# A change to a kernel

A Trainium2 kernel in raw Bass. Each change is traced through the code before it is run; then its result is given, and at the end why.

## The inputs

From the reference program:

~~~python
kernel_name = 'mk_adaln_ffn_d4_seqx_r4_2f38bd'
~~~

The reference program's inputs, by name, type and shape:

~~~text
x: float32 [32, 64, 1024]
cond_128: float32 [32, 128]
fside_S_0: float32 [64]
L0_cond_W0: float32 [128, 128]
L0_cond_b0: float32 [128]
L0_cond_W1: float32 [128, 128]
L0_cond_b1: float32 [128]
L0_cond_W2: float32 [128, 8]
L0_cond_b2: float32 [8]
L0_cond_weight: float32 [8, 64, 64, 1]
L0_cond_bias_k: float32 [8, 64]
L0_ffn_route_w: float32 [8, 1024]
L0_ffn_A: float32 [8, 16, 1024]
L0_ffn_Bw: float32 [8, 1024, 16]
L1_cond_weight: float32 [64, 16, 9]
L1_cond_c_weight: float32 [64, 128]
L1_ffn_weight: float32 [1024, 1024]
L1_ffn_bias: float32 [1024]
L2_cond_weight: float32 [64, 16, 9]
L2_cond_c_weight: float32 [64, 128]
L2_ffn_base_w: float32 [1024, 1024]
L2_ffn_base_b: float32 [1024]
L2_ffn_A: float32 [64, 1024]
L2_ffn_B: float32 [16, 1024, 64]
L2_ffn_router_w: float32 [16, 1024]
L3_cond_W0: float32 [128, 128]
L3_cond_b0: float32 [128]
L3_cond_W1: float32 [128, 128]
L3_cond_b1: float32 [128]
L3_cond_W2: float32 [128, 8]
L3_cond_b2: float32 [8]
L3_cond_weight: float32 [8, 64, 64, 1]
L3_cond_bias_k: float32 [8, 64]
L3_ffn_gate_w: float32 [1024, 8]
L3_ffn_up_w: float32 [1024, 2048]
L3_ffn_down_w: float32 [2048, 1024]
L3_ffn_fc1_w: float32 [1024, 512]
L3_ffn_fc2_w: float32 [512, 1024]
L3_ffn_expert_w: float32 [512, 512]
L3_ffn_ln_gamma: float32 [1024]
L3_ffn_ln_beta: float32 [1024]
~~~

## The kernel

This version passes the check below. Parts that the changes do not touch are left out, as marked.

~~~python
from contextlib import ExitStack
import concourse.bass as bass
from concourse import mybir
F32 = mybir.dt.float32
F32R = mybir.dt.float32r
ALU = mybir.AluOpType
ACT = mybir.ActivationFunctionType
AX = mybir.AxisListType
P = 128
BATCH, CH, D = 32, 64, 1024
NT = BATCH * CH // P
KC = D // P
HALF = D // 2
# ... lines 14 to 25 left out
LN_EPS = 1e-5
BIG = 3.0e38
PACK = [("cT", BATCH), ("w0_0", P), ("w0_1", P), ("w1_0", P), ("w1_1", P), ("w2_0", NK), ("w2_1", NK), ("b0_0", 1), ("b0_1", 1),
        ("b1_0", 1), ("b1_1", 1), ("cw", 2 * CH)]
KR = BATCH + NK
SMALL = D
BF16, I32 = mybir.dt.bfloat16, mybir.dt.int32
PAIRS = 2 * NT * P
NEXP = PAIRS // P + E2 - 1
NGRP = -(-NEXP // 4)
RW = R2 + 1
LOWER, UPPER = 18368, 83904
TABLES = 161728
# ... lines 39 to 47 stand in the diff
        if at > origin:
            room.enter_context(nc.sbuf_tensor("below_" + name, [P, (at - origin) // 4], F32))
        return room.enter_context(nc.sbuf_tensor(name, shape, dt))
class Scope:
    def __init__(self, nc, ctx):
        self.nc, self.ctx, self.owned = nc, ctx, []
    def sb(self, name, shape, dt=F32):
        return self.ctx.enter_context(self.nc.sbuf_tensor(name, shape, dt))
    def split(self, name, shape):
        return self.sb(name + "_hi", shape, F32R), self.sb(name + "_lo", shape, F32R)
    def banks(self, name, n):
        return [self.ctx.enter_context(self.nc.psum_tensor(f"{name}{i}", [P, HALF], F32)) for i in range(n)]
    def semaphore(self, name):
# ... lines 61 to 81 left out
def split_small(dve, order, at, both, half, high, low):
    dve.tensor_scalar(high, both, 4097.0, None, ALU.mult).then_inc(order, 1)
    dve.wait_ge(order, at + 1)
    dve.tensor_tensor(low, high, both, ALU.subtract).then_inc(order, 1)
    dve.wait_ge(order, at + 2)
    dve.tensor_tensor(high, high, low, ALU.subtract).then_inc(order, 1)
    dve.wait_ge(order, at + 3)
    dve.tensor_tensor(low, both, high, ALU.subtract).then_inc(order, 1)
    dve.wait_ge(order, at + 4)
    return at + 4
def exact_quotients(dve, order, at, out, den, tmp, n):
# ... lines 93 to 101 left out
    at = split_small(dve, order, at + 3, both, n, high, low)
# ... lines 103 to 117 left out
    dve.tensor_tensor(out, q, r, ALU.subtract).then_inc(order, 1)
# ... lines 119 to 130 left out
def first_buffers(nc):
    def at(name, address, shape, dt=F32):
        return place(nc, UPPER, name, address, shape, dt)
# ... lines 134 to 146 left out
    names["xT"] = [at(f"xT{i}", address, [P, KC, P]) for i, address in enumerate((182208, 194496))]
    names["X"], names["Xs"] = [at(n, address, [P, 2 * GROUPS, P]) for n, address in (("X3", 194496), ("Xs3", 198592))]
# ... lines 149 to 152 left out
def phase_first(nc, K, A, SC):
    with ExitStack() as ctx:
# ... lines 155 to 172 left out
        po = s_.banks("po", 2)
        pv = s_.banks("pv", 2)
        in_mm, mid_mm = (pm, pv[0]), (po[0], po[1])
# ... lines 176 to 193 left out
        def _(sp):
# ... lines 195 to 210 left out
            for s in range(NT + 1):
                if s < NT:
                    sp.wait_ge(x1_made, 2 * (s + 1))
                    sp.dma_start(SC["x1"][s], x[:, s, :]).then_inc(x1_stored[s % 4], 16)
                    for c in SPLIT_AT.get(s, ()):
# ... lines 216 to 218 left out
                if t >= 0:
# ... lines 220 to 222 left out
                    elif t == XS - 1:
# ... lines 224 to 265 left out
        def _(pe):
# ... lines 267 to 339 left out
            for c in range(8):
                if c >= 2:
                    pe.wait_ge(agg_out, c - 1)
                pe.matmul(po[c % 2][0:2 * BATCH, :], attT[:], kern[:, c * HALF:(c + 1) * HALF], start=True, stop=True).then_inc(agg_mm, 1)
# ... lines 344 to 353 left out
            for s in range(NT + LAG0):
# ... lines 355 to 373 left out
                for c in SPLIT_AT.get(s, ()):
                    weight(c)
                if 0 <= s - 1 < NT:
# ... lines 377 to 379 left out
                    for i in range(2):
                        if s >= 2:
                            pe.wait_ge(x1_made, 2 * (s - 2) + i + 1)
                        pe.matmul(po[i][:], whT[:], wb[:, i * HALF:(i + 1) * HALF], start=True, stop=True).then_inc(o_mm, 1)
# ... lines 384 to 389 left out
        def _(act):
            def turned_x(t):
                for i in range(2):
# ... lines 393 to 395 left out
                    act.copy(xT[turning(t)][:, 4 * i:4 * i + 4, :], pt[i][:].rearrange("k (p o) -> k p o", p=4)).then_inc(xT_made, 1)
            def head_out(t):
# ... lines 398 to 400 left out
                act.copy(hp[:, t % SLOTS, :], ph[:, 0:P + E0]).then_inc(hp_made, 1)
# ... lines 402 to 420 left out
            act.copy(attT[:], pv[0][0:KR, 0:2 * BATCH]).then_inc(att_turned, 1)
            head_out(2)
            turned_x(3)
            for c in range(8):
                act.wait_ge(agg_mm, c + 1)
                act.copy(agg[:, c * HALF:(c + 1) * HALF], po[c % 2][0:2 * BATCH, :]).then_inc(agg_out, 1)
# ... lines 427 to 430 left out
            for s in range(NT + LAG0 - 1):
# ... lines 432 to 443 left out
                for c in SPLIT_AT.get(s, ()):
                    for i in range(2):
                        act.wait_ge(turned, 2 * c + i + 1)
                        act.copy(K["cbT"][:, 4 * i:4 * i + 4, c * P:(c + 1) * P],
                                 pt[i][:].rearrange("p (k o) -> p k o", k=4)).then_inc(taken, 1)
                if s < NT:
# ... lines 450 to 452 left out
                    act.copy(whT[:], pm[:, 2 * P:3 * P]).then_inc(whT_made, 1)
                t = {NT - 1: NT - 2, NT + 1: NT - 1}.get(s)
# ... lines 455 to 459 left out
        def _(dve):
# ... lines 461 to 471 left out
            def weight_round(c):
                dve.tensor_scalar(raw[:, c, :], raw[:, c, :], quo[:, c:c + 1], ROUND, ALU.mult, ALU.add).then_inc(w_step, 1)
                dve.wait_ge(w_step, W0 + QUOTS + c + 2)
                dve.tensor_scalar(raw[:, c, :], raw[:, c, :], ROUND, None, ALU.subtract).then_inc(rounded, 1)
# ... lines 476 to 495 left out
            dve.tensor_tensor(lg[:], lg[:], m2[:].unsqueeze(2).to_broadcast([BATCH, 2, NK]), ALU.subtract).then_inc(mlp_step, 1)
# ... lines 497 to 520 left out
            for s in range(NT + LAG0):
# ... lines 522 to 555 left out
                if 0 <= s - 1 < NT:
                    slot = x[:, s - 1, :]
                    for i in range(2):
                        dve.wait_ge(o_mm, 2 * (s - 1) + i + 1)
                        half = slice(i * HALF, (i + 1) * HALF)
                        dve.tensor_tensor(slot[:, half], po[i][:], slot[:, half], ALU.add).then_inc(x1_made, 1)
# ... lines 562 to 568 left out
        last = pe.matmul(cols, xs[:, b * GROUPS + g, :], taps[1][:, g, :], start=False, stop=True)
    return last
def load_windows(sp, dram, t, dst, sem, parts=range(KC)):
# ... lines 572 to 574 left out
def shift_windows(act, xs, x, sem):
    act.copy(xs[0:CH, :, 0:P - 1], x[0:CH, :, 1:P]).then_inc(sem, 1)
    act.copy(xs[CH:P, :, 1:P], x[CH:P, :, 0:P - 1]).then_inc(sem, 1)
# ... lines 578 to 629 left out
def phase_l1(nc, K, A, SC, s_, buf, ahead):
# ... lines 631 to 648 left out
    group_of = [g for g, (t0, n) in enumerate(GROUPED) for _ in range(n)]
# ... lines 650 to 710 left out
    def gpsimd(pool):
# ... lines 712 to 714 left out
        for s in range(NT):
            pool.wait_ge(x1_loaded[s % 2], 16 * (s // 2 + 1))
            pool.tensor_tensor(x1[:, s % 2, :], x1[:, s % 2, :], bias[:], ALU.add).then_inc(xb, 1)
            if s == NT - 1:
                ahead["y2_low"](pool)
            k = s - LATE
            if 0 <= k < KC:
                pool.wait_ge(base_rounded, k + 1)
                pool.wait_ge(z_lo, KC + k + 1)
                pool.tensor_tensor(base_lo[:, k, :], stage[:], base_hi[:, k, :].bitcast(F32), ALU.subtract).then_inc(base_rest, 1)
    def scalar(act):
        def high(t):
# ... lines 727 to 729 left out
            act.copy(z[t][0][:], y[:, t, :, :]).then_inc(z_hi, 1)
# ... lines 731 to 738 left out
        def latent_out(n):
# ... lines 740 to 742 left out
            act.copy(gout[:, n % 2, :], pg[n % 2][:]).then_inc(g_out, 1)
# ... lines 744 to 757 left out
        for s in range(NT):
# ... lines 759 to 783 left out
            if 0 <= k < KC:
                act.wait_ge(base_loaded, 16 * (k + 1))
                act.wait_ge(z_lo, k + 1)
                act.copy(base_hi[:, k, :], stage[:]).then_inc(base_rounded, 1)
# ... lines 788 to 791 left out
            if s == NT - 2:
                act.wait_ge(peaked, PEAKS * len(GROUPED))
                ahead["y2_high"](act)
            if s - LAG - 2 >= 0:
                ahead["router_out"](act, s - LAG - 2)
    def vector(dve):
# ... lines 798 to 830 left out
        def round_(t0, n):
            dve.wait_ge(scaled, t0 + n)
            for p in range(KC):
                part = y[:, t0:t0 + n, p, :]
                dve.tensor_scalar(part, part, shift[:, p:p + 1], shift[:, p:p + 1], ALU.add, ALU.subtract).then_inc(rounded, 1)
        def low(t):
# ... lines 837 to 840 left out
            dve.tensor_tensor(z[t][1][:], y[:, t, :, :], z[t][0][:].bitcast(F32), ALU.subtract).then_inc(z_lo, 1)
# ... lines 842 to 920 left out
    def tensor(pe):
# ... lines 922 to 937 left out
        def product(t, h):
            if t >= 1:
                pe.wait_ge(x2_part, 2 * (t - 1) + h + 1)
            for k in range(KC):
                last = split_product(pe, pf[h][:], [v[:, k, :] for v in z[t]],
                                     [K["cbT"][:, k, h * HALF:(h + 1) * HALF]], k == 0, k == KC - 1)
            last.then_inc(f_mm, 1)
        def latent(a, b):
            for unit in range(a, b):
                n, l = unit // NLAT, unit % NLAT
                k = LATENT[n]
                chunk, at = [(K["fcA"], 0), (K["fcB"], 4), (K["fcC"], 6)][0 if k < 4 else 1 if k < 6 else 2]
# ... lines 950 to 953 left out
                last = pe.matmul(pg[n % 2][:], chunk[:, l, (k - at) * P:(k - at + 1) * P], K["exp"][:, l, :],
# ... lines 955 to 1002 left out
def l2_buffers(nc, s_):
    def at(name, address, shape, dt=F32):
        return place(nc, UPPER, name, address, shape, dt)
    def both(name, address, shape, apart):
        return [at(f"{name}_{part}", address + i * apart, shape, F32R) for i, part in enumerate(("hi", "lo"))]
# ... lines 1008 to 1010 left out
    names["y2s"] = both("l2_y2s", 149440, [P, D], 4 * D)
# ... lines 1012 to 1015 left out
    names["below"], names["every"] = [at(n, TABLES + 3584 + 256 * i, [P, P], BF16) for i, n in enumerate(("ranks_below", "ranks_every"))]
    names["pos"] = at("pair_pos", TABLES + 3584, [P, 2 * NT], I32)
    names["G"], names["Gd"] = at("pair_rows", slot(8), [P, 3, 4, RW]), at("pair_twice", slot(7), [P, 2, 4, 2, R2])
    names["res"] = at("router_res", LAST, [P, NT, R2])
    names["brow_raw"], names["brow"] = at("l2_bias_raw", slot(4), [BR, D]), at("l2_bias", slot(4), [BR, D], F32R)
    names["bias_tmp"] = at("l2_bias_row", slot(3), [BR, D])
    names["val"] = at("pair_val", slot(9), [P, 2 * NT, RW])
    free = slot(9) + 8 * NT * RW
# ... lines 1024 to 1027 left out
        size = 1
        for n in shape[1:]:
            size *= n
        free += -(-size * (2 if dt == BF16 else 4) // 64) * 64
    assert free <= slot(13), free
    names["compare"] = at("route_compare", slot(9) + 8 * NT * RW, [P, 48, E2])
    names["prod"] = at("route_prod", slot(9) + 8 * NT * RW + 4 * NT * E2, [P, 2, NT, E2])
    free = 223168
    for name, n in (("m", NT), ("kmax", NT), ("m2", NT), ("e2", NT), ("z", NT), ("tot", NT), ("w", 2 * NT),
                    ("tiles", 2 * E2), ("scan1", 2 * E2), ("scan2", 2 * E2)):
        names[name] = at("route_" + name, free, [P, n])
        free += 4 * n
    assert free <= LAST, free
    names["expert_of"], names["ids"] = at("expert_of", 223168, [P, 48], I32), at("pair_ids", 223360, [P, 48], I32)
# ... lines 1042 to 1051 stand in the diff
    return names
def l3_low_buffers(nc):
    names, free = {}, LOWER
    names["dn"], names["hid"] = [[], []], []
    for v in range(2):
        for i in range(2):
            names["dn"][v].append([place(nc, LOWER, f"down{v}{i}_{part}", free + 4 * D * n, [P, D], F32R)
                                   for n, part in enumerate(("hi", "lo"))])
            free += 8 * D
    for v in range(2):
        names["hid"].append([place(nc, LOWER, f"hid{v}_{part}", free + 8 * D * n, [P, 2, NT // 2 * P], F32R)
                             for n, part in enumerate(("hi", "lo"))])
        free += 16 * D
    return names
def l3_buffers(nc, s_):
    def at(name, address, shape, dt=F32):
        return place(nc, UPPER, name, address, shape, dt)
    names = {}
    names["up"] = [[at(f"up{i}_{part}", address + 4 * D * n, [P, D], F32R) for n, part in enumerate(("hi", "lo"))]
                   for i, address in enumerate((149440, slot(2)))]
    names["raw"] = [at("raw0", 157632, [P, D]), at("raw1", slot(4), [P, D])]
    names["scratch"] = at("scratch", TABLES, [P, D])
    names["x3b"], names["act_f"] = at("l3_x3b", slot(0), [P, 2, D]), at("hidden", slot(5), [P, 2, HALF])
    names["acc"] = at("acc", slot(6), [P, NT // 2, D])
# ... lines 1076 to 1087 left out
def phase_l2(nc, K, A, SC, s_, buf, first, prior):
    B, B_raw, y2s, y2, war, blank, lg, below, every, pos, expert_of, ids, G, Gd, res, brow, brow_raw, bias_tmp, val, taken, pick = [buf[n] for n in (
        "B B_raw y2s y2 war blank lg below every pos expert_of ids G Gd res brow brow_raw bias_tmp val taken pick").split()]
    half_tmp, rT, eo, x3, d, mats, bias3, y3, y3h, y, y_raw, ea, tr, po = [buf[n] for n in (
        "half_tmp rT eo x3 d mats bias3 y3 y3h y y_raw ea tr po").split()]
    ge, key, lg2, ex, posf, steps, count, steps_int, pair_int, compare, prod = [buf[n] for n in (
        "ge key lg2 ex posf steps count steps_int pair_int compare prod").split()]
    m, kmax, m2, e2, z, tot, w, tiles, scan1, scan2 = [buf[n] for n in "m kmax m2 e2 z tot w tiles scan1 scan2".split()]
    base = K["l2_base"]
    mats_src = SC["mats"][1].rearrange("(t b) (i o) -> t b i o", b=2, i=CH)
    bias3_rows = SC["bias3"].rearrange("b o -> (b o)")
    ranks = tr[1]
    po = [po[0:2], po[2:4]]
# ... lines 1101 to 1106 stand in the diff
    G_loaded, B_loaded = s_.slot_sems("pair_loaded", 3), s_.slot_sems("l2_B_loaded", 4)
    (war_loaded, tables_step, blank_stored, r_mm, routed_out, y2_hi, y2_lo, base_mm, x3p_made, bias_zeroed, bias_loaded, bias_hi, bias_lo,
     ones_cut, gate_hi, gate_lo, ids_made, route, exps, rank_mm, val_stored, B_top, B_half, B_rest) = s_.sems(
        "l2_war_loaded route_tables blank_stored router_mm router_out y2_hi y2_lo base_mm x3_base l2_bias_zeroed l2_bias_loaded l2_bias_hi "
        "l2_bias_lo ones_cut gate_hi gate_lo pair_ids route_step exp_done rank_mm pairs_stored l2_B_top l2_B_half l2_B_rest")
    (row_ids, twice, tr_mm, r_hi, r_lo, eo_mm, eo_act, eo_dve, mats_zeroed, d_first, x3_made, y_mm, y3_made, y3_hi, y3_lo) = s_.sems(
        "row_ids pair_twice pair_turned rT_hi rT_lo expert_mm expert_out_act expert_out_dve mats3_zeroed delta_first x3_made y3_mm y3_made "
        "y3_hi y3_lo")
    def chunk(c):
        return slice(c * HALF, (c + 1) * HALF)
    def rows_of(g):
        return min(4, NEXP - 4 * g)
    def load_war(act):
        act.dma_start(war[:], A["l2_war"]).then_inc(war_loaded, 16)
    def load_first_y2(act):
        for c in range(2):
            act.dma_start(y2[:, chunk(c)], tile_of(SC["y2T"], 0)[:, chunk(c)]).then_inc(y_loaded[c], 16)
    def first_y2_high(act):
        for c in range(2):
            act.wait_ge(y_loaded[c], 16)
            act.copy(y2s[0][:, chunk(c)], y2[:, chunk(c)]).then_inc(y2_hi, 1)
    def first_y2_low(pool):
        for c in range(2):
            pool.wait_ge(y2_hi, c + 1)
            pool.tensor_tensor(y2s[1][:, chunk(c)], y2[:, chunk(c)], y2s[0][:, chunk(c)].bitcast(F32), ALU.subtract).then_inc(y2_lo, 1)
# ... lines 1132 to 1145 left out
        if t >= 2:
            pe.wait_ge(routed_out, 2 * (t - 1))
        for k in range(KC):
            last = pe.matmul(ea[t % 2][:, 0:R2 + E2], prior["y2"][:, t % 2, k, :], war[:, k, :], start=k == 0, stop=k == KC - 1)
        last.then_inc(r_mm, 1)
    def router_out(act, t):
        act.wait_ge(r_mm, t + 1)
        if t == 0:
            act.wait_ge(blank_stored, 16)
            for stored in K["g_stored"]:
                act.wait_ge(stored, 16 * KC // 2)
        act.copy(lg[:, t, :], ea[t % 2][:, R2:R2 + E2]).then_inc(routed_out, 1)
        act.copy(res[:, t, :], ea[t % 2][:, 0:R2]).then_inc(routed_out, 1)
# ... lines 1159 to 1164 stand in the diff
        def x3_in(t):
            if t >= 4:
                sp.wait_ge(x3_loaded[t % 4], 16 * (t // 4))
            sp.dma_start(x3[t][:], tile_of(SC["x2"], t)).then_inc(x3_loaded[t % 4], 16)
        def x3_again(t):
            old = X3_BEFORE[t]
            sp.wait_ge(x3b_stored[old % 4], 16 * (old // 4 + 1))
            sp.wait_ge(y_mm, 2 * (old + 1))
            x3_in(t)
        def y2_in(t, c):
            sp.wait_ge(prior["y2_stored"][t % 2], 16 * (t // 2 + 1))
            sp.wait_ge(y2_lo, 2 * (t - 1) + c + 1)
            sp.dma_start(y2[:, chunk(c)], tile_of(SC["y2T"], t)[:, chunk(c)]).then_inc(y_loaded[c], 16)
# ... lines 1178 to 1185 left out
        def deltas_in(t):
            if t >= 2:
                sp.wait_ge(x3_made, t - 1)
# ... lines 1189 to 1193 left out
        for row in (brow_raw[0:1, :], brow_raw[BR - 1:BR, :], bias_tmp[BR - 1:BR, :]):
            sp.dma_start(row, A["L2_ffn_base_b"].partition_broadcast(1)).then_inc(bias_loaded, 16)
        y2_in(1, 0)
        y2_in(1, 1)
        x3_in(0)
        prior["store_y2"](sp, NT - 2)
        sp.wait_ge(bias_lo, 1)
        x3_in(1)
        y2_in(2, 0)
# ... lines 1203 to 1207 left out
        x3_in(2)
        prior["store_y2"](sp, NT - 1)
        x3_in(3)
        B_in(1)
        sp.wait_ge(prior["conv_done"], 2 * (NT - 1))
        x3_in(4)
        y2_in(2, 1)
        B_in(2)
        x3_in(5)
        y2_in(3, 0)
        B_in(3)
        y2_in(3, 1)
        B_in(4)
        y2_in(4, 0)
        B_in(5)
        y2_in(4, 1)
        B_in(6)
        y2_in(5, 0)
        B_in(7)
        y2_in(5, 1)
        y2_in(6, 0)
        y2_in(6, 1)
        for stored in prior["y2_stored"]:
            sp.wait_ge(stored, 16 * NT // 2)
        sp.wait_ge(r_mm, NT)
        sp.wait_ge(val_stored, 16 * 2 * NT)
        for g in range(3):
            rows_in(g)
        sp.wait_ge(B_rest, E2)
        x3_in(6)
# ... lines 1238 to 1266 stand in the diff
        first["raw"](sp, 1)
    def gpsimd(pool):
        pool.wait_ge(prior["base_rest"], KC)
        pool.memset(brow_raw[:], 0.0).then_inc(bias_zeroed, 1)
        pool.wait_ge(prior["conv_done"], 2 * NT)
        pool.wait_ge(prior["y2_made"], 2 * NT)
        pool.iota(pair_int[:], [[P, 2 * NT]], base=0, channel_multiplier=1).then_inc(ids_made, 1)
        pool.iota(steps_int[:], [[1, 48]], base=0, channel_multiplier=0).then_inc(ids_made, 1)
        pool.wait_ge(ids_made, 2)
        pool.tensor_copy(val[:, :, R2], pair_int[:]).then_inc(ids_made, 1)
        pool.tensor_copy(steps[:], steps_int[:]).then_inc(ids_made, 1)
        pool.wait_ge(ids_made, 4)
        pool.wait_ge(blank_stored, 16)
# ... lines 1280 to 1287 left out
            pool.wait_ge(eo_dve, i + 1)
            pool.indirect_dma_start(SC["eo"], bass.IndirectOffsetOnAxis(ap=ids[:, i:i + 1], axis=0), eo[i % 4][:], None,
                                    bounds_check=PAIRS - 1, oob_is_err=False).then_inc(eo_stored[i % 4], 16)
        for s in range(9):
            for t in mixed_tiles(s):
                pool.wait_ge(x3_made, t + 1)
                pool.wait_ge(x3p_made, 2 * (t + 1))
                pool.dma_start(tile_of(SC["x3b"], t), x3[t][:]).then_inc(x3b_stored[t % 4], 16)
            for t in mixed_tiles(s):
                if t >= NT // 2:
                    n = t - NT // 2
                    pool.wait_ge(y3_hi, t + 1)
                    pool.dma_start(SC["y3"][0][:, :, n * P:(n + 1) * P],
# ... lines 1301 to 1307 stand in the diff
            act.wait_ge(base_mm, 2 * (t - 1) + c + 1)
            act.copy(y2s[0][:, chunk(c)], y2[:, chunk(c)]).then_inc(y2_hi, 1)
        def B_split(e):
            if e == 0:
                act.wait_ge(prior["y2_made"], 2 * NT)
            if e % 4 == 0:
                act.wait_ge(B_loaded[e // 4], 32)
            if e:
                act.wait_ge(B_rest, e)
            act.copy(half_tmp[R2:P, :], B_raw[R2:P, e, :]).then_inc(B_half, 1)
            act.copy(B[0:R2, e, :], B_raw[0:R2, e, :]).then_inc(B_top, 1)
        def pair_rows_twice(g):
            n = rows_of(g)
            act.wait_ge(G_loaded[g % 3], 16 * (g // 3 + 1))
            if g >= 2:
                act.wait_ge(tr_mm, g - 1)
            act.copy(Gd[:, g % 2, 0:n, :, :], G[:, g % 3, 0:n, 0:R2].unsqueeze(2).to_broadcast([P, n, 2, R2])).then_inc(twice, 1)
        def r_high(g):
            n = rows_of(g) * P
            act.wait_ge(tr_mm, g + 1)
            if g >= 2:
                act.wait_ge(eo_mm, 8 * (g - 1))
            act.copy(rT[g % 2][0][:, 0:n], tr[g % 2][:, 0:n]).then_inc(r_hi, 1)
        def expert_out(i):
            act.wait_ge(eo_mm, 2 * i + 1)
            if i >= 4:
                act.wait_ge(eo_stored[i % 4], 16 * (i // 4))
            act.copy(eo[i % 4][:, 0:HALF], out_banks[i % 2][0][:]).then_inc(eo_act, 1)
# ... lines 1336 to 1344 left out
        act.copy(K["gate_s"][:, :, 0, :], K["gate"][:]).then_inc(gate_hi, 1)
        act.copy(K["ones_r"][:], K["ones"][:]).then_inc(ones_cut, 1)
# ... lines 1347 to 1350 left out
        act.copy(brow[:], brow_raw[:]).then_inc(bias_hi, 1)
        prior["shift_tile"](act, NT - 1)
        y2_high(1, 0)
# ... lines 1354 to 1360 left out
        y2_high(1, 1)
        y2_high(2, 0)
        for n in range(8):
            B_split(2 * n)
            B_split(2 * n + 1)
            y2_high((n + 5) // 2, (n + 5) % 2)
        y2_high(6, 1)
        pair_rows_twice(0)
        pair_rows_twice(1)
        r_high(0)
        y2_high(7, 0)
        for g in range(NGRP):
            if g + 1 < NGRP:
                r_high(g + 1)
            for n in range(rows_of(g)):
# ... lines 1376 to 1391 stand in the diff
                    if t == NT // 2 - 1:
                        act.wait_ge(x3b_stored[1], 16 * 2)
                        act.wait_ge(x3b_stored[2], 16 * 2)
                    cols = slice(t * P, (t + 1) * P)
                    act.copy(y[0][:, :, cols], y_raw[:, :, cols]).then_inc(y3_hi, 1)
# ... lines 1397 to 1408 stand in the diff
    def vector(dve):
        def y2_low(t, c):
            dve.wait_ge(y2_hi, 2 * t + c + 1)
            dve.tensor_tensor(y2s[1][:, chunk(c)], y2[:, chunk(c)], y2s[0][:, chunk(c)].bitcast(F32), ALU.subtract).then_inc(y2_lo, 1)
# ... lines 1413 to 1422 stand in the diff
        def spread(small):
            return small.unsqueeze(2).to_broadcast([P, NT, E2])
        desc = K["desc"][:].unsqueeze(1).to_broadcast([P, NT, E2])
        pad, own = slice(0, E2), slice(E2, 2 * E2)
        def choose():
            dve.wait_ge(routed_out, 2 * NT)
            dve.memset(taken[:, NT, :], 0.0).then_inc(route, 1)
            dve.tensor_reduce(m[:].unsqueeze(2), lg[:], AX.X, ALU.max).then_inc(route, 1)
            dve.wait_ge(route, 2)
            dve.tensor_tensor(ge[:], lg[:], spread(m[:]), ALU.is_ge).then_inc(route, 1)
            dve.tensor_tensor(ex[:], lg[:], spread(m[:]), ALU.subtract).then_inc(route, 1)
            dve.wait_ge(route, 3)
            dve.tensor_tensor(key[:], ge[:], desc, ALU.mult).then_inc(route, 1)
# ... lines 1436 to 1445 left out
            dve.tensor_tensor(e2[:], m2[:], m[:], ALU.subtract).then_inc(route, 1)
# ... lines 1447 to 1473 left out
        def rank():
            for n, t in enumerate((tiles, scan1, scan2)):
# ... lines 1476 to 1479 left out
            dve.tensor_scalar(tiles[:, own], tiles[:, own], ROUND, ROUND, ALU.add, ALU.subtract).then_inc(route, 1)
# ... lines 1481 to 1489 left out
            dve.tensor_tensor(tiles[:, pad], scan2[:, own], tiles[:, own], ALU.subtract).then_inc(route, 1)
# ... lines 1491 to 1508 left out
            dve.tensor_scalar(expert_of[:], count[:], E2 - 1.0, float(D), ALU.min, ALU.mult).then_inc(route, 1)
        def row_numbers(g):
            n = rows_of(g)
            dve.wait_ge(G_loaded[g % 3], 16 * (g // 3 + 1))
            dve.tensor_copy(ids[:, 4 * g:4 * g + n], G[:, g % 3, 0:n, R2]).then_inc(row_ids, 1)
        def r_low(g):
            n = rows_of(g) * P
            dve.wait_ge(r_hi, g + 1)
            dve.tensor_tensor(rT[g % 2][1][:, 0:n], tr[g % 2][:, 0:n], rT[g % 2][0][:, 0:n].bitcast(F32), ALU.subtract).then_inc(r_lo, 1)
        def expert_out(i):
            dve.wait_ge(eo_mm, 2 * i + 2)
            if i >= 4:
                dve.wait_ge(eo_stored[i % 4], 16 * (i // 4))
# ... lines 1522 to 1531 stand in the diff
        def y3_out(t):
# ... lines 1533 to 1553 stand in the diff
        dve.tensor_tensor(K["gate_s"][:, :, 1, :], K["gate"][:], K["gate_s"][:, :, 0, :].bitcast(F32), ALU.subtract).then_inc(gate_lo, 1)
        dve.wait_ge(gate_lo, 1)
        dve.tensor_tensor(K["gate"][0:2 * EG, 0, :], K["ident"][0:2 * EG, 0:EG], K["ident"][0:2 * EG, EG:2 * EG], ALU.add).then_inc(gate_lo, 1)
        dve.wait_ge(gate_lo, 2)
        prior["conv_out"](dve, NT - 2)
        dve.wait_ge(bias_hi, 1)
        dve.tensor_tensor(brow[BR - 1:BR, :], bias_tmp[BR - 1:BR, :], brow[BR - 1:BR, :].bitcast(F32), ALU.subtract).then_inc(bias_lo, 1)
        y2_low(1, 0)
        prior["conv_out"](dve, NT - 1)
        choose()
        y2_low(1, 1)
        base_out(0)
        weigh()
        y2_low(2, 0)
# ... lines 1568 to 1571 left out
        y2_low(2, 1)
        base_out(1)
        experts_of_tiles()
        for n in range(1, 8):
            B_low(2 * n)
            B_low(2 * n + 1)
            y2_low((n + 5) // 2, (n + 5) % 2)
            if n % 2 == 0:
                base_out(n // 2 + 1)
        dve.memset(mats[:], 0.0).then_inc(mats_zeroed, 1)
        y2_low(6, 1)
        base_out(5)
        row_numbers(0)
        row_numbers(1)
        r_low(0)
        y2_low(7, 0)
        for g in range(NGRP):
            if g + 1 < NGRP:
                r_low(g + 1)
            for n in range(rows_of(g)):
# ... lines 1592 to 1607 stand in the diff
                y3_low(t)
# ... lines 1609 to 1626 stand in the diff
        def base_bias(t):
            if t == 0:
# ... lines 1629 to 1635 stand in the diff
            for k in range(4 * c, 4 * c + 4):
                for h in range(2):
                    last = base_part(t, k, h)
            if c:
                base_bias(t)
            else:
                last.then_inc(base_mm, 1)
        def rank_pairs():
            pe.wait_ge(route, R1A)
            pe.wait_ge(prior["scaled"], NT)
            flat = taken[:].rearrange("p t e -> p (t e)")
            pe.matmul(ranks[:, 0:(NT + 1) * E2], below[:], flat, start=True, stop=False)
            for n in range(1, NT + 1):
                last = pe.matmul(ranks[:, n * E2:(NT + 1) * E2], every[:], flat[:, 0:(NT + 1 - n) * E2], start=False, stop=n == NT)
            last.then_inc(rank_mm, 1)
        def turn_rows(g):
            pe.wait_ge(twice, g + 1)
            if g >= 2:
                pe.wait_ge(r_lo, g - 1)
            elif g == 1:
# ... lines 1656 to 1658 left out
            last.then_inc(tr_mm, 1)
        def expert_tile(i):
            g, n = i // 4, i % 4
            if n == 0:
                pe.wait_ge(r_lo, g + 1)
# ... lines 1664 to 1667 left out
            for h in range(2):
# ... lines 1669 to 1671 left out
                last.then_inc(eo_mm, 1)
        def mix(t):
            pe.wait_ge(x3_made, t + 1)
            pe.wait_ge(x3p_made, 2 * (t + 1))
# ... lines 1676 to 1681 left out
            for h in range(2):
                for c in range(4):
                    last = pe.matmul(py[t % 2][h][:, c * P:(c + 1) * P], x3[t][:, (4 * h + c) * P:(4 * h + c + 1) * P],
# ... lines 1685 to 1687 left out
        base_chunk(0, 0)
# ... lines 1689 to 1693 left out
        base_chunk(0, 1)
        base_chunk(1, 0)
        rank_pairs()
        base_chunk(1, 1)
        for t in range(2, 6):
            base_chunk(t, 0)
            base_chunk(t, 1)
        base_chunk(6, 0)
        turn_rows(0)
        pe.wait_ge(B_top, E2)
        pe.wait_ge(B_rest, E2)
        pe.wait_ge(route, R2A + 4)
        pe.wait_ge(x3p_made, 2 * 6)
        pe.wait_ge(routed_out, 2 * NT)
        for g in range(NGRP):
            if g + 1 < NGRP:
# ... lines 1710 to 1724 stand in the diff
                x3b_stored=x3b_stored, x3p_made=x3p_made, y3_made=y3_made,
                ahead=dict(war=load_war, y2_load=load_first_y2, y2_high=first_y2_high, y2_low=first_y2_low, tables=make_tables,
                           router=router, router_out=router_out, r_mm=r_mm))
def split_product(pe, out, lhs, rhs, first, last):
    pairs = [(0, 0)] + [(0, 1)] * (len(rhs) > 1) + [(1, 0)] * (len(lhs) > 1)
    for n, (a, b) in enumerate(pairs):
        mm = pe.matmul(out, lhs[a], rhs[b], start=first and n == 0, stop=last and n == len(pairs) - 1)
    return mm
def phase_l3(nc, K, A, SC, out, s_, buf, prior):
    HT = NT // 2
    TOK = HT * P
    NB = TOK // HALF
    dn, hid, scratch, logits, top, gate_sum, sums, up, raw, acc, x3b, act_f, gamma, pu_all, pd = [buf[n] for n in (
# ... lines 1738 to 1740 left out
    y_ready, y3_stored, x3b_stored, x3p_made, y3_made = [prior[n] for n in (
        "y_ready y3_stored x3b_stored x3p_made y3_made").split()]
# ... lines 1743 to 1757 left out
    def mixed_stored(eng):
        for sem in x3b_stored:
            eng.wait_ge(sem, 16 * NT // 4)
        for sem in y3_stored:
            eng.wait_ge(sem, 32 * NT // 4)
    def first_up_hi(act, i):
        act.wait_ge(up_loaded[i], 16)
        act.copy(up[i][0][:], raw[i][:]).then_inc(up_hi, 1)
    def first_up_lo(dve, i):
        dve.wait_ge(up_hi, i + 1)
        dve.tensor_tensor(up[i][1][:], raw[i][:], up[i][0][:].bitcast(F32), ALU.subtract).then_inc(up_lo, 1)
# ... lines 1769 to 1787 left out
    def sync(sp):
# ... lines 1789 to 1798 left out
        for half in range(2):
            for r in range(2):
                pair(NPAIR * half + r, r, r, False, asked=half == 0 and r == 0)
            if half == 0:
                sp.wait_ge(y3_stored[1], 32 * NT // 4)
# ... lines 1804 to 1809 left out
    def gpsimd(pool):
        def load_y(g):
            for sem in y3_stored:
                pool.wait_ge(sem, 32 * NT // 4)
            for n in range(NB):
                pool.wait_ge(up_mm, Q * (g + 1) - NB + 1 + n)
                for part in range(2):
                    cols = slice(n * HALF, (n + 1) * HALF)
                    pool.dma_start(y[part][:, :, cols], SC["y3"][part][:, :, cols]).then_inc(y_loaded[n], 16)
        def add_beta(half):
            for sem in x3b_stored:
# ... lines 1821 to 1823 left out
        def body(g, u, use, half, front, back, lat=False, lat_back=False, first=False, end=False):
# ... lines 1825 to 1831 left out
            if front:
                for i in range(2):
                    pool.wait_ge(dn_hi, 2 * g + i + 1)
                    pool.tensor_tensor(dn[u][i][1][:], raw[i][:], dn[u][i][0][:].bitcast(F32), ALU.subtract).then_inc(dn_lo, 1)
# ... lines 1836 to 1839 left out
    def scalar(act):
        def up_part(g, i):
            act.wait_ge(up_loaded[i], 16 * (g + 1))
            act.wait_ge(up_mm, Q * g + (ORDER.index(NB * i + NB - 1 if i else 1) + 1 if isinstance(g, int) and g == 1 else NB * (i + 1)))
            act.copy(up[i][0][:], raw[i][:]).then_inc(up_hi, 1)
        def dn_part(u, use, i):
            act.wait_ge(dn_loaded[u][i], 16 * use)
            act.copy(dn[u][i][0][:], raw[i][:]).then_inc(dn_hi, 1)
# ... lines 1848 to 1863 left out
        def body(g, u, use, half, front, back, lat=False, lat_back=False, first=False, end=False):
# ... lines 1865 to 1874 left out
            if opening:
                act.wait_ge(x3b_stored[0], 16 * 4)
                act.wait_ge(y3_made, 2 * NT)
            def turn_gate(n):
# ... lines 1879 to 1881 left out
                act.copy(gT[:, n * HALF:(n + 1) * HALF], pd[n][0][0:2 * EG, :]).then_inc(gT_made, 1)
# ... lines 1883 to 1885 left out
            for k, q in enumerate(ORDER if opening else range(Q)):
# ... lines 1887 to 1892 left out
                if lat:
                    act.copy(hid[u][0][:, i, cols], pu[q]).then_inc(h_hi, 1)
                else:
# ... lines 1896 to 1901 left out
                    act.copy(hid[u][0][:, i, cols], act_f[:, k % 2, :]).then_inc(h_hi, 1)
# ... lines 1903 to 1911 left out
    def vector(dve):
        def up_rest(g, i):
            dve.wait_ge(up_hi, 2 * g + i + 1)
            dve.tensor_tensor(up[i][1][:], raw[i][:], up[i][0][:].bitcast(F32), ALU.subtract).then_inc(up_lo, 1)
        first_up_lo(dve, 1)
        def add(g, t, half, lat_back, first, end):
            dve.wait_ge(dn_mm, HT * g + 2 * (t + 1) if end else HT * (g + 1) + t + 1)
            T = HT * half + t
            for h in range(2):
                part, bank = acc[:, t, h * HALF:(h + 1) * HALF], pd[t % 2][h][:]
                if first:
                    last = dve.tensor_copy(part, bank)
                elif lat_back:
                    last = dve.scalar_tensor_tensor(out=part, in0=bank, scalar=gate_sum[:, T:T + 1], in1=part,
                                                    op0=ALU.mult, op1=ALU.add,
                                                    accum_out=sums[:, T, h:h + 1] if end else None)
                else:
                    last = dve.tensor_tensor(part, bank, part, ALU.add)
# ... lines 1930 to 1946 left out
        def gate_top(half):
            dve.wait_ge(g_turned, half + 1)
            if half == 0:
                dve.wait_ge(y3_stored[1], 32 * NT // 4)
# ... lines 1951 to 1958 left out
        def body(g, u, use, half, front, back, lat=False, lat_back=False, first=False, end=False):
# ... lines 1960 to 1974 left out
            elif first:
                mixed_stored(dve)
            opening = isinstance(g, int) and g == 0
            for k, q in enumerate(ORDER if opening else range(Q)):
                if front:
                    i, cols = q // NB, slice((q % NB) * HALF, (q % NB + 1) * HALF)
                    dve.wait_ge(h_hi, Q * g + k + 1)
                    dve.tensor_tensor(hid[u][1][:, i, cols], pu[q] if lat else act_f[:, k % 2, :],
                                      hid[u][0][:, i, cols].bitcast(F32), ALU.subtract).then_inc(h_lo, 1)
# ... lines 1984 to 1993 left out
    def tensor(pe):
# ... lines 1995 to 1999 left out
        def upward(g, q, half):
# ... lines 2001 to 2004 left out
            for k in range(KC):
                last = split_product(pe, pu[q], [w[:, k * P:(k + 1) * P] for w in up[i]],
                                     [v[:, k, n * HALF:(n + 1) * HALF] for v in y], k == 0, k == KC - 1)
            last.then_inc(up_mm, 1)
        def downward(g, u, t):
# ... lines 2010 to 2014 left out
            for h in range(2):
                for i in range(2):
                    last = split_product(pe, pd[t % 2][h][:], [w[:, i, t * P:(t + 1) * P] for w in hid[v]],
                                         [w[:, h * HALF:(h + 1) * HALF] for w in dn[v][i]], i == 0, i == 1)
            last.then_inc(dn_mm, 1)
        def downward_both(g, t):
# ... lines 2021 to 2027 left out
            for h in range(2):
                for n in range(4):
                    v, i = n // 2, n % 2
                    last = split_product(pe, pd[t % 2][h][:], [w[:, i, t * P:(t + 1) * P] for w in hid[v]],
                                         [w[:, h * HALF:(h + 1) * HALF] for w in dn[v][i]], n == 0, n == 3)
            last.then_inc(dn_mm, 2)
        def body(g, u, use, half, front, back, lat=False, lat_back=False, first=False, end=False):
# ... lines 2035 to 2054 left out
            if isinstance(g, int) and g == 0:
                pe.wait_ge(x3p_made, 2 * NT)
# ... lines 2057 to 2065 left out
            elif isinstance(g, int) and g % NPAIR == 0 and front:
# ... lines 2067 to 2075 left out
            elif not end:
# ... lines 2077 to 2085 left out
def build(nc, A, out):
    SC = {}
    for name, shape in (("bias3", (BATCH, CH)), ("g", (NLAT, P, KC, P)), ("x1", (NT, P, D)), ("x2", (NT, P, D)),
                        ("y2T", (NT, P, D)), ("x3b", (NT, P, D))):
        SC[name] = nc.dram_tensor("scratch_" + name, shape, F32).ap()
    SC["ctx"] = [nc.dram_tensor(f"scratch_ctx{i}", (BATCH, CH), F32).ap() for i in range(2)]
    SC["mats"] = [nc.dram_tensor(f"scratch_mats{i}", (BATCH, CH * CH), F32).ap() for i in range(2)]
    SC["y3"] = [nc.dram_tensor(f"scratch_y3_{part}", (P, KC, NT // 2 * P), F32).ap() for part in ("hi", "lo")]
    SC["pairs"] = nc.dram_tensor("scratch_pairs", ((NEXP + 1) * P, RW), F32).ap()
    SC["eo"] = nc.dram_tensor("scratch_expert_out", (PAIRS, D), F32).ap()
    SC["g2"] = SC["g"].rearrange("c p k j -> c p (k j)")
    with ExitStack() as ctx:
        s = Scope(nc, ctx)
        K = dict(ident=s.sb("ident", [P, P]))
        with ExitStack() as shared:
            K["ones"] = Scope(nc, shared).sb("ones", [P, P])
        K["ones_r"], K["desc"], K["gate"] = s.sb("ones_r", [P, P], F32R), s.sb("desc", [P, E2]), s.sb("gate", [P, KC, EG])
# ... lines 2103 to 2125 left out
        z_one = [place(nc, UPPER, f"z_one_{part}", 194496 + 4 * D * i, [P, KC, P], F32R) for i, part in enumerate(("hi", "lo"))]
# ... lines 2127 to 2168 left out
def lay_out(i):
# ... lines 2170 to 2181 left out
    for n, L in enumerate("03"):
# ... lines 2183 to 2200 left out
    for n, L in enumerate("12"):
        w = np.asarray(i[f"L{L}_cond_weight"]).reshape(GROUPS, GI, GI, TAPS).transpose(3, 2, 0, 1)
        for p in range(KC):
            for q in range(KC):
                for part, k in enumerate((p - q + PAD, p - q + PAD + (KC if p < PAD else -KC))):
# ... lines 2206 to 2236 left out
~~~

## The check

Each version is built for the chip and then run in the instruction-level simulator with its race detector on. The run must end, and the outputs must be finite and agree with the reference within bounds. A version can fail by a data race, a semaphore race, a deadlock, NaN or inf, wrong values, a read of memory that it has not written, or a refusal by the build. The simulator fills memory that was never written with NaN and refuses most reads of bytes that still belong to an earlier tile.

## Change 1, to the kernel above

~~~diff
--- before.py
+++ after.py
@@ -39,9 +39,9 @@
 LAST = 224096
 def slot(n):
     return 165824 + 4 * D * n
-X3_AT = [2, 3, 5, 6, 0, 1, 13, 7, 8, 2, 3, 6, 5, 0, 8, 6]
-X3_BEFORE = {9: 0, 10: 1, 11: 3, 12: 2, 13: 4, 14: 8, 15: 11}
-X3_STEP = {1: (9, 10), 2: (11, 12), 3: (13,), 5: (14,), 6: (15,)}
+X3_AT = [2, 3, 5, 6, 0, 1, 13, None, 8, 7, 3, 6, 5, 0, 8, 6]
+X3_BEFORE = {10: 1, 11: 3, 12: 2, 13: 4, 14: 8, 15: 11}
+X3_STEP = {1: (10,), 2: (11, 12), 3: (13,), 5: (14,), 6: (15,)}
 BR = 33
 def place(nc, origin, name, at, shape, dt=F32):
     with ExitStack() as room:
@@ -1042,10 +1042,10 @@
     names["half_tmp"] = at("l2_B_half", slot(13), [P, D], F32R)
     names["rT"] = [both(f"pair_rT{i}", (LAST, TABLES)[i], [P, HALF], 4 * HALF) for i in range(2)]
     names["eo"] = [at(f"expert_out{i}", slot(9 + i), [P, D]) for i in range(4)]
-    names["x3"] = [at(f"l2_x3_{t}", slot(n), [P, D]) for t, n in enumerate(X3_AT)]
+    names["x3"] = [at(f"l2_x3_{t}", LAST if n is None else slot(n), [P, D]) for t, n in enumerate(X3_AT)]
     names["d"] = [[at(f"delta{u}{j}", slot(9 + 2 * u + j), [P, D]) for j in range(2)] for u in range(2)]
     names["mats"], names["bias3"] = at("mats3", 228288, [P, 2, P]), at("l2_bias3", TABLES, [P, 2, P])
-    names["y3"] = [at("l2_y3_0", slot(7), [P, D]), at("l2_y3_1", LAST, [P, D])]
+    names["y3"] = [at(f"l2_y3_{i}", address, [P, D]) for i, address in enumerate((slot(2), slot(7), LAST))]
     names["y3h"] = [at("l2_y3h_0", slot(1), [P, D], F32R), at("l2_y3h_1", slot(13), [P, D], F32R)]
     names["y"], names["y_raw"] = both("y3", UPPER, [P, KC, D], 4 * KC * D), at("y3_raw", UPPER + 4 * KC * D, [P, KC, D])
     names["ea"], names["tr"], names["po"] = s_.banks("l2_ea", 2), s_.banks("l2_tr", 2), s_.banks("l2_po", 4)
@@ -1101,6 +1101,7 @@
     out_banks = [ea, po[1]]
     py = [ea, tr]
     R1A, R1B, R2A = 15, 23, 36
+    INSIDE = 7
     mats_loaded, bias3_loaded, d_loaded, y3_stored, y_ready, y_loaded = [s_.slot_sems(n) for n in (
         "mats3_loaded bias3_loaded delta_loaded y3_stored y_ready l2_y_loaded").split()]
     x3_loaded, x3b_stored, eo_stored = s_.slot_sems("l2_x3_loaded", 4), s_.slot_sems("x3b_stored", 4), s_.slot_sems("expert_stored", 4)
@@ -1159,6 +1160,10 @@
     def all_expert_rows(eng):
         for b, sem in enumerate(eo_stored):
             eng.wait_ge(sem, 16 * len(range(b, NEXP, 4)))
+    def bank(t):
+        return t % 2 if t <= INSIDE - 1 else (t + 1) % 2
+    def y3_place(t):
+        return 2 if t % 2 else int(t > NT // 2)
     def mixed_tiles(s):
         return (2 * s - 2, 2 * s - 1) if s else ()
     def sync(sp):
@@ -1238,29 +1243,36 @@
         y2_in(7, 0)
         for g in range(3, NGRP):
             rows_in(g)
-            if g == 6:
-                y2_in(7, 1)
-        y2_in(8, 0)
-        sp.wait_ge(tr_mm, NGRP)
+            if g == 3:
+                y2_in(INSIDE, 1)
+            if g == 7:
+                y2_in(INSIDE + 1, 0)
+            if g == 9:
+                y2_in(INSIDE + 1, 1)
+        sp.wait_ge(r_lo, NGRP)
         x3_in(7)
         sp.wait_ge(twice, NGRP)
         sp.wait_ge(row_ids, NGRP)
         x3_in(8)
+        y2_in(INSIDE + 2, 0)
+        sp.wait_ge(eo_mm, 8 * (NGRP - 1))
+        sp.wait_ge(tr_mm, NGRP)
+        x3_in(9)
         all_expert_rows(sp)
         deltas_in(0)
         deltas_in(1)
-        y2_in(8, 1)
+        y2_in(INSIDE + 2, 1)
         for s in range(9):
-            if 9 + s < NT:
-                y2_in(9 + s, 0)
-            elif 9 + s == NT:
+            if 10 + s < NT:
+                y2_in(10 + s, 0)
+            elif 10 + s == NT:
                 sp.wait_ge(y2_lo, 2 * NT)
                 first["raw"](sp, 0)
             for t in mixed_tiles(s):
                 if t + 2 < NT:
                     deltas_in(t + 2)
-            if 9 + s < NT:
-                y2_in(9 + s, 1)
+            if 10 + s < NT:
+                y2_in(10 + s, 1)
             for t in X3_STEP.get(s, ()):
                 x3_again(t)
         sp.wait_ge(base_mm, 2 * NT)
@@ -1301,7 +1313,7 @@
                                    y3h[t % 2][:].bitcast(F32).rearrange("p (k j) -> p k j", k=KC)).then_inc(y3_stored[t % 2], 16)
                     pool.wait_ge(y3_lo, n + 1)
                     pool.dma_start(SC["y3"][1][:, :, n * P:(n + 1) * P],
-                                   y3[t % 2][:].rearrange("p (k j) -> p k j", k=KC)).then_inc(y3_stored[t % 2], 16)
+                                   y3[y3_place(t)][:].rearrange("p (k j) -> p k j", k=KC)).then_inc(y3_stored[t % 2], 16)
     def scalar(act):
         def y2_high(t, c):
             act.wait_ge(y_loaded[c], 16 * (t + 1))
@@ -1376,16 +1388,19 @@
                 expert_out(4 * g + n)
                 if n == 1 and g + 2 < NGRP:
                     pair_rows_twice(g + 2)
-            if g == 9:
-                y2_high(7, 1)
+            if g == 4:
+                y2_high(INSIDE, 1)
+            if g == 8:
+                y2_high(INSIDE + 1, 0)
+        y2_high(INSIDE + 1, 1)
         act.wait_ge(eo_mm, 2 * NEXP)
         act.wait_ge(mats_zeroed, 1)
         mats_in(0)
         mats_in(1)
         for s in range(9):
-            if 8 + s < NT:
-                y2_high(8 + s, 0)
-                y2_high(8 + s, 1)
+            if 9 + s < NT:
+                y2_high(9 + s, 0)
+                y2_high(9 + s, 1)
             for t in mixed_tiles(s):
                 act.wait_ge(y3_made, 2 * (t + 1))
                 if t < NT // 2:
@@ -1397,12 +1412,12 @@
                 else:
                     if t >= NT // 2 + 2:
                         act.wait_ge(y3_stored[t % 2], 32 * ((t - NT // 2) // 2))
-                    act.copy(y3h[t % 2][:], y3[t % 2][:]).then_inc(y3_hi, 1)
+                    act.copy(y3h[t % 2][:], y3[y3_place(t)][:]).then_inc(y3_hi, 1)
                 if t + 2 < NT:
                     mats_in(t + 2)
         act.wait_ge(base_mm, 2 * NT)
         first["up_hi"](act, 0)
-        act.wait_ge(x3b_stored[1], 16 * 3)
+        act.wait_ge(y3_stored[0], 32)
         act.wait_ge(x3b_stored[2], 16 * 3)
         act.wait_ge(y_mm, 2 * 11)
         first["up_hi"](act, 1)
@@ -1413,10 +1428,8 @@
         def base_out(t):
             dve.wait_ge(x3_loaded[t % 4], 16 * (t // 4 + 1))
             dve.wait_ge(base_mm, 2 * (t + 1))
-            if t == NT - 1:
-                dve.wait_ge(x3_made, NT)
             for h in range(2):
-                dve.tensor_tensor(x3[t][:, chunk(h)], po[t % 2][h][:], x3[t][:, chunk(h)], ALU.add).then_inc(x3p_made, 1)
+                dve.tensor_tensor(x3[t][:, chunk(h)], po[bank(t)][h][:], x3[t][:, chunk(h)], ALU.add).then_inc(x3p_made, 1)
         def B_low(e):
             dve.wait_ge(B_half, e + 1)
             dve.tensor_tensor(B[R2:P, e, :], B_raw[R2:P, e, :], half_tmp[R2:P, :].bitcast(F32), ALU.subtract).then_inc(B_rest, 1)
@@ -1522,10 +1535,7 @@
             dve.tensor_copy(eo[i % 4][:, HALF:D], out_banks[i % 2][1][:]).then_inc(eo_dve, 1)
         def add_deltas(t):
             dve.wait_ge(d_loaded[t % 2], 32 * (t // 2 + 1))
-            if t == NT - 1:
-                dve.wait_ge(x3_loaded[t % 4], 16 * (t // 4 + 1))
-            else:
-                dve.wait_ge(x3p_made, 2 * (t + 1))
+            dve.wait_ge(x3p_made, 2 * (t + 1))
             dve.tensor_tensor(x3[t][:], x3[t][:], d[t % 2][0][:], ALU.add).then_inc(d_first, 1)
             dve.wait_ge(d_first, t + 1)
             dve.tensor_tensor(x3[t][:], x3[t][:], d[t % 2][1][:], ALU.add).then_inc(x3_made, 1)
@@ -1533,21 +1543,22 @@
             dve.wait_ge(bias3_loaded[t % 2], 16 * (t // 2 + 1))
             if t >= NT // 2 + 2:
                 dve.wait_ge(y3_stored[t % 2], 32 * ((t - NT // 2) // 2))
-            elif t == NT // 2:
-                dve.wait_ge(x3b_stored[3], 16 * 2)
+            old = {NT // 2: 0, NT // 2 + 1: 7, NT // 2 + 2: 9}.get(t)
+            if old is not None:
+                dve.wait_ge(x3b_stored[old % 4], 16 * (old // 4 + 1))
             for h in range(2):
                 dve.wait_ge(y_mm, 2 * t + h + 1)
                 if t < NT // 2:
                     out = y_raw[:, 4 * h:4 * h + 4, t * P:(t + 1) * P]
                 else:
-                    out = y3[t % 2][:, chunk(h)].rearrange("p (c k) -> p c k", c=4)
+                    out = y3[y3_place(t)][:, chunk(h)].rearrange("p (c k) -> p c k", c=4)
                 dve.tensor_tensor(out, py[t % 2][h][:].rearrange("p (c k) -> p c k", c=4),
                                   bias3[:, t % 2, :].unsqueeze(1).to_broadcast([P, 4, P]), ALU.add).then_inc(y3_made, 1)
         def y3_low(t):
             cols = slice(t * P, (t + 1) * P)
             dve.wait_ge(y3_hi, t + 1)
             if t >= NT // 2:
-                dve.tensor_tensor(y3[t % 2][:], y3[t % 2][:], y3h[t % 2][:].bitcast(F32), ALU.subtract).then_inc(y3_lo, 1)
+                dve.tensor_tensor(y3[y3_place(t)][:], y3[y3_place(t)][:], y3h[t % 2][:].bitcast(F32), ALU.subtract).then_inc(y3_lo, 1)
                 return
             dve.tensor_tensor(y[1][:, :, cols], y_raw[:, :, cols], y[0][:, :, cols].bitcast(F32), ALU.subtract).then_inc(y_ready[t // 4], 1)
         dve.wait_ge(gate_hi, 1)
@@ -1592,16 +1603,22 @@
                 expert_out(4 * g + n)
                 if n == 1 and g + 2 < NGRP:
                     row_numbers(g + 2)
-            if g == 9:
-                base_out(6)
-                y2_low(7, 1)
+                if n == 1 and g == 4:
+                    base_out(INSIDE - 1)
+            if g == 4:
+                y2_low(INSIDE, 1)
+            if g == 8:
+                y2_low(INSIDE + 1, 0)
+        y2_low(INSIDE + 1, 1)
+        base_out(INSIDE)
         for s in range(9):
             for t in mixed_tiles(s):
                 add_deltas(t)
+            if 9 + s < NT:
+                y2_low(9 + s, 0)
+                y2_low(9 + s, 1)
             if 8 + s < NT:
-                y2_low(8 + s, 0)
-                y2_low(8 + s, 1)
-            base_out(7 + s)
+                base_out(8 + s)
             for t in mixed_tiles(s):
                 y3_out(t)
             for t in mixed_tiles(s):
@@ -1609,18 +1626,18 @@
         first["up_lo"](dve, 0)
     def tensor(pe):
         def base_part(t, k, h):
-            return split_product(pe, po[t % 2][h][:], [v[:, k * P:(k + 1) * P] for v in y2s],
+            return split_product(pe, po[bank(t)][h][:], [v[:, k * P:(k + 1) * P] for v in y2s],
                                  [v[:, k, chunk(h)] for v in base], k == 0, False)
         def base_start(t, c):
             if c == 0:
                 if t >= 2:
-                    pe.wait_ge(x3p_made, 2 * (t - 1))
+                    pe.wait_ge(x3p_made, 2 * (t if t == INSIDE else t - 1))
                 elif t == 1:
                     pe.wait_ge(prior["y2_made"], 2 * NT)
                 else:
                     pe.wait_ge(prior["x2_part"], 2 * NT)
                     pe.wait_ge(prior["base_rest"], KC)
-                if t == 7:
+                if t == INSIDE + 1:
                     pe.wait_ge(eo_act, NEXP - 1)
                     pe.wait_ge(eo_dve, NEXP - 1)
             pe.wait_ge(y2_lo, 2 * t + c + 1)
@@ -1629,7 +1646,7 @@
                 pe.wait_ge(bias_lo, 1)
                 pe.wait_ge(ones_cut, 1)
             for h in range(2):
-                last = pe.matmul(po[t % 2][h][:], K["ones_r"][0:BR, :], brow[:, chunk(h)], start=False, stop=True)
+                last = pe.matmul(po[bank(t)][h][:], K["ones_r"][0:BR, :], brow[:, chunk(h)], start=False, stop=True)
             last.then_inc(base_mm, 1)
         def base_chunk(t, c):
             base_start(t, c)
@@ -1710,15 +1727,19 @@
                 turn_rows(g + 1)
             for n in range(rows_of(g)):
                 expert_tile(4 * g + n)
-            if g == 0:
-                base_start(6, 1)
-            if g < 8:
-                base_part(6, 4 + g // 2, g % 2)
-            if g == 8:
-                base_bias(6)
+            t, k = (INSIDE - 1, 4 + g) if g < 4 else (INSIDE, g - 4)
+            if k % 4 == 0:
+                base_start(t, k // 4)
+            for h in range(2):
+                last = base_part(t, k, h)
+            if k == 7:
+                base_bias(t)
+            elif k == 3:
+                last.then_inc(base_mm, 1)
         for s in range(9):
-            base_chunk(7 + s, 0)
-            base_chunk(7 + s, 1)
+            if 8 + s < NT:
+                base_chunk(8 + s, 0)
+                base_chunk(8 + s, 1)
             for t in mixed_tiles(s):
                 mix(t)
     return dict(sync=sync, gpsimd=gpsimd, scalar=scalar, vector=vector, tensor=tensor, y_ready=y_ready, y3_stored=y3_stored,
~~~

### Trace

1. Hunks in order.
 - `X3_AT`, `X3_BEFORE`, `X3_STEP`: x3[7] leaves slot(7), x3[8] stays in slot(8), x3[9] goes from slot(2) to slot(7).
 - Buffers: x3[7] is placed at `LAST`; `y3` gets three places: slot(2), slot(7), `LAST`.
 - `INSIDE = 7`, and helpers `bank(t)`, `y3_place(t)`.
 - sync: `y2_in` for 7 and 8 moves inside the row loop; new waits stand before `x3_in(7)`, `x3_in(8)`, `x3_in(9)`; the step loop starts at tile 10.
 - gpsimd, scalar, vector: `y3_place` names; `y2_high`/`y2_low` move; waits change for y3, add_deltas and the tail.
 - tensor: tiles 6 and 7 of the base product run inside the expert loop, PSUM `po[bank(t)]`; tile 8 waits for the expert banks.

2. Sizes. B_split runs to 15 and `B_in` to 7, so E2 = 16. PAIRS = 2·16·128 = 4096, NEXP = 32 + 15 = 47, NGRP = 12, and group 11 has 3 rows. x3[7] covers 224096 to 228192, below `mats` at 228288. No space problem.

3. Does `bank` put two live tiles in one pair of banks? Values: tile 5 → 1, 6 → 0, 7 → 0, 8 → 1, 9 → 0. Tiles 6 and 7 share po[0]. `base_start(7, 0)` waits `x3p_made` ≥ 14, which is base_out(6). Tile 8 is in po[1], which is `out_banks[1]` for odd expert tiles, the last being 45; `eo_act`, `eo_dve` ≥ 46 cover it. Tile 9 waits `x3p_made` ≥ 16, base_out(7). Closed by those waits.

4. Can the interleaved loop deadlock? PE groups 0 to 3 run tile 6, k = 4..7; group 3 ends with `base_bias(6)`, base_mm = 14. At group 4 PE issues expert tiles 16 to 19, then waits x3p_made ≥ 14. DVE issues base_out(6) after expert_out(17), which needs eo_mm ≥ 36, issued already. That wait is met.
 Act `y2_high(7, 1)` after group 4 needs base_mm ≥ 14 and y_loaded[1] ≥ 128; sync issues `y2_in(7, 1)` at g = 3, with y2_lo ≥ 14 from y2_low(6, 1), before the loop. PE needs y2_lo ≥ 16 at group 8; DVE gives it after group 4. `y2_high(8, 0)` after group 8 needs base_mm ≥ 15, given at PE group 7 (k = 3). `y2_in(8, 0)` needs y2_lo ≥ 15, and `y2_in(8, 1)` at g = 9 needs 16. `y2_high(8, 1)` after the loop needs base_mm ≥ 16, given at group 11, k = 7. No cycle appears on these lines.

5. Who owns the bytes at `LAST` when x3[7] is loaded? `names["rT"] = [both(f"pair_rT{i}", (LAST, TABLES)[i], [P, HALF], 4 * HALF) ...]`: rT[0] hi is 224096 to 226144 and lo is 226144 to 228192. That is exactly x3[7]. rT[0] serves the even groups, so its last use is group 10, expert tiles 40 to 43, whose matmuls bring eo_mm from 80 to 88.

6. What holds `x3_in(7)` back? The new code reads `sp.wait_ge(r_lo, NGRP)` then `x3_in(7)`. Inside `x3_in`, t = 7 adds x3_loaded[3] ≥ 16, the load of tile 3, long done. r_lo = 12 comes from r_low(11), which waits r_hi ≥ 12. r_high(11) waits tr_mm ≥ 12 and `eo_mm` ≥ 8·(11 − 1) = 80, meaning groups 0 to 9. Group 11 writes rT[1], so it has no cause to wait for group 10.
 The earlier sync waits do not help: `y2_in(8, 1)` at g = 9 needs y2_lo ≥ 16, met after DVE group 4, and the later rows_in(10), rows_in(11) use G slots 1 and 2. Part of rows_in is left out, but the row loads must precede pair_rows_twice(11), itself before r_high(11), so they cannot wait for the end of group 10: act issues pair_rows_twice(11) in its group 9 and r_high(11) before expert_out(40).

7. Might PE order cover it by chance? PE issues turn_rows(11) at the head of its group 10 trip, then tiles 40 to 43. DVE issues r_low(11) at the head of its group 10 trip, before expert_out(40). `out_banks` has two pairs, so tile 42 reuses tile 40's pair and its data must be copied out first, the second half by DVE's expert_out(40), queued behind r_low(11). The reads of rT[0] by tiles 42 and 43 therefore follow r_lo = 12, while sync may issue the DMA at that value. The Trainium skill's DMA page says the ordering available is a completion semaphore waited on before issue; its SBUF page gives DMA separate ports, so nothing in hardware holds the write back.
 The wait that would cover group 10, `sp.wait_ge(eo_mm, 8 * (NGRP - 1))` = 88, stands after `x3_in(8)` and just before `x3_in(9)`, too late for `LAST`. The DMA write into x3[7] and the PE reads of rT[0] are unordered.

8. The other two loads. x3[8] in slot(8) overwrites G: `twice` and `row_ids` ≥ 12 cover both readers. x3[9] in slot(7) overwrites Gd, read by turn_rows; tr_mm ≥ 12 covers that. Both close.

9. y3 places. y3_out(8) writes slot(2), old = 0: x3b_stored[0] ≥ 16. y3_out(9) writes `LAST`, old = 7: x3b_stored[3] ≥ 32. y3_out(10) writes slot(7), old = 9: x3b_stored[1] ≥ 48. The mix readers are earlier on PE and covered by y_mm. From t = 10 `y3_stored[t % 2]` guards reuse. These close.

10. Weighing: banks, the y2 pipeline and the y3 places hold. The load of x3[7] over rT[0] lacks an order against group 10's matmuls, and step 7 shows the reads by tiles 42 and 43 necessarily come after the value the load waits for. The forecast is that the race detector reports this write against the matmul read; corrupted expert outputs would only come later.

Verdict before the run: it fails with a data race (chance of passing: 4 in 100).

### Result

The version failed with a data race.

~~~text
RaceCondition: Single-core race (core 0)
WRITE(l2_x3_7) without proper synchronization with prior op READ(pair_rT0_hi) which is PE instruction #2248, but this WRITE is only synchronized with PE instructions through #2245. The current op is SDMA packets on HWDGE queue of SP (qSPDynamicHW) engines 0,1,2,3,4,5,6,7,8,9,10,11,12,13,14,15 (#396 on engine 0).
Prior Instruction I-9639 :  PE Matmult out=[dt.float32@l2_ea1_set:[[512, 128], [1, 512]]] in=[dt.float32r@l2_B_set:R[PE_tmp_9637][[16384, 128], [1, 512]], dt.float32r@pair_rT0_hi_set:[[512, 128], [1, 128]]] start_tensor_calc=True stop_tensor_calc=False tile_size=(128, 128) tile_position=(0, 0) 
Current Instruction I-2526 :  SP DMACopy wait:S[l2_x3_loaded3]>=16 out=[dt.float32@l2_x3_7_set:[[1024, 128], [1, 1024]]] in=[dt.float32@scratch_x2_set+917504:[[1024, 128], [1, 1024]]] queue=qSPDynamicHW mode=Copy oob_is_err=True cce_op=AluOpType.bypass single_packet=False ant_dge_precooked=True  update:S[l2_x3_loaded3]+=16
~~~

## Trying a fix

Steps 5 to 7 found this fault. The message's WRITE(l2_x3_7), I-2526, is `x3_in(7)`; its READ(pair_rT0_hi), PE #2248, is an expert matmul of group 10, beyond #2245 that `r_lo` covers. The count `eo_mm` ≥ 88 must precede that load.

~~~diff
--- before.py
+++ after.py
@@ -1251,4 +1251,5 @@
                 y2_in(INSIDE + 1, 1)
         sp.wait_ge(r_lo, NGRP)
+        sp.wait_ge(eo_mm, 8 * (NGRP - 1))
         x3_in(7)
         sp.wait_ge(twice, NGRP)
@@ -1256,5 +1257,4 @@
         x3_in(8)
         y2_in(INSIDE + 2, 0)
-        sp.wait_ge(eo_mm, 8 * (NGRP - 1))
         sp.wait_ge(tr_mm, NGRP)
         x3_in(9)
~~~

Tiles 0 to 43 each add two to `eo_mm`, so 88 marks the end of every read of rT[0]; group 11 reads rT[1]. No deadlock appears: `base_out(7)` and `y2_high(9, 0)` stand after the expert loops, and `y2_in(8, 1)` is issued before the moved wait. `x3_in(9)` keeps that order through sync. The remaining risk is a second race among the new y3 places or the tail waits, which this race stopped the run from reaching. Chance of passing: 85 in 100.

The patched version passed the check.

The run confirms that no race or deadlock is left in the check; the patched version was not run on a chip. The patch cures the fault by moving an existing wait, and keeps the change's placements. It gives up an overlap: `x3_in(8)` and `y2_in(INSIDE + 2, 0)` now also stand behind `eo_mm` 88, which neither needs. No run tested the y3 places or the tail waits alone.

## Why change 1 failed

The rule, from the code: the bytes of rT[0] may be reloaded only after a wait that is ordered after their last reader, here `eo_mm` ≥ 88. `r_lo` 12 says only that group 11's operand in rT[1] has been written. Of the expert matmuls it rests only on those of groups 0 to 9. The kernel before the change had `x3[7]` in slot(7), Gd's bytes, behind `tr_mm` 12.

A chip would be exposed too (not run): the DMA page makes a completion semaphore the ordering available, and the SBUF page gives DMA its own ports, so x2 data could replace expert operands.

The trace in hindsight. Steps 5 to 7 decided it: the shared 4096 bytes, `r_lo` 12 resting only on `eo_mm` 80, and 88 waited too late. Step 1 misreads the sync hunk in two places: `y2_in(7, 0)` stays before the row loop and `y2_in(7, 1)` was already inside it (at g == 6), and the waits on `twice` and `row_ids` before `x3_in(8)` are unchanged lines. Neither slip bears on the verdict. Step 7's claim that tiles 42 and 43 necessarily read after `r_lo` 12 rests on bank waits of `expert_tile` that are left out; the message names only one read, likely of tile 40, which needs no such wait. The message settles the missing order. The patched version keeps the placement of `x3[7]`, the banks, the in-loop base tiles and the y3 places, so the check finds no fault in what steps 3, 4, 8 and 9 closed.

To carry over. When a buffer moves onto bytes of a double-buffered operand, find the last group that uses that parity and check that the reload waits for something ordered after that group's reads, such as its consumer's count. A producer count for the other parity's group covers them only if it rests on those reads.
